# A change to a kernel

A Trainium2 kernel in raw Bass. Each change is traced through the code before it is run; then its result is given, and at the end why.

## The inputs

From the reference program:

~~~python
kernel_name = 'mk_xattn_ffn_d1_seqx_r4_236a9b'
_drawn_inputs = setup_inputs
def setup_inputs(seed: int=0):
    np.random.seed(seed)
    _w = jnp.asarray
    def _rec_inputs():
        import jax
        import jax.numpy as jnp
        _rk = jax.random.key(seed)
        x = -0.0002928 + 1 * jax.random.normal(jax.random.fold_in(_rk, 1), (2, 1024, 256), jnp.float32)
        _lenS = 1024 - jax.random.randint(jax.random.fold_in(_rk, 7), (2,), 0, max(1, 1024 // 4) + 1, jnp.int32)
        _lenS2 = 154 - jax.random.randint(jax.random.fold_in(_rk, 8), (2,), 0, max(1, 154 // 4) + 1, jnp.int32)
        _ctx_1024P = jax.random.normal(jax.random.fold_in(_rk, 11), (2, 16, 256), jnp.float32)
        _ctx_1024c = jax.random.dirichlet(jax.random.fold_in(_rk, 511), 0.3 * jnp.ones((16,), jnp.float32), (2, 154))
        _ctx_1024t = jnp.einsum('bsk,bkd->bsd', _ctx_1024c, _ctx_1024P)
        _ctx_1024t = _ctx_1024t * jax.lax.rsqrt(jnp.mean(jnp.square(_ctx_1024t)) + 1e-12) * 0.953939
        ctx_1024 = 0.000227908 + 0.99994 * (_ctx_1024t + 0.3 * jax.random.normal(jax.random.fold_in(_rk, 611), (2, 154, 256), jnp.float32))
        return (x, ctx_1024)
    x, ctx_1024 = _rec_inputs()
    def _L0_xattn_setup():
        import jax, jax.numpy as jnp
        import numpy as np
        HEADS = 16
        key = jax.random.key(seed)
        ks = jax.random.split(key, 6)
        b, n, m, dim = (2, 512, 128, 256)
        s = dim ** (-0.5)
        return {'x': jax.random.normal(ks[0], (b, n, dim), jnp.float32), 'mem': jax.random.normal(ks[1], (b, m, dim), jnp.float32), 'Wq': jax.random.normal(ks[2], (dim, dim), jnp.float32) * s, 'Wkv': jax.random.normal(ks[3], (dim, 2 * dim), jnp.float32) * s, 'Wout': jax.random.normal(ks[4], (dim, dim), jnp.float32) * s, 'bout': jnp.zeros((dim,), jnp.float32)}
    _L0_xattn_all = _L0_xattn_setup()
    _L0_xattn_in = {k: v for k, v in _L0_xattn_all.items() if k in ('Wq', 'Wkv', 'Wout', 'bout')}
    del _L0_xattn_all
    def _L0_ffn_setup():
        import jax, jax.numpy as jnp
        import numpy as np
        key = jax.random.key(seed)
        k0, k1, k2, k3 = jax.random.split(key, 4)
        B, S, D, F, E = (8, 512, 256, 512, 8)
        x = jax.random.normal(k0, (B, S, D), dtype=jnp.float32)
        Wg = jax.random.normal(k1, (D, E), dtype=jnp.float32) * 0.02
        W1 = jax.random.normal(k2, (E, D, F), dtype=jnp.float32) * 0.02
        W2 = jax.random.normal(k3, (E, F, D), dtype=jnp.float32) * 0.02
        return {'x': x, 'Wg': Wg, 'W1': W1, 'W2': W2}
    _L0_ffn_all = _L0_ffn_setup()
    _L0_ffn_in = {k: v for k, v in _L0_ffn_all.items() if k in ('Wg', 'W1', 'W2')}
    del _L0_ffn_all
    return {'x': x, 'ctx_1024': ctx_1024, 'L0_xattn_Wq': _L0_xattn_in['Wq'], 'L0_xattn_Wkv': _L0_xattn_in['Wkv'], 'L0_xattn_Wout': _L0_xattn_in['Wout'], 'L0_xattn_bout': _L0_xattn_in['bout'], 'L0_ffn_Wg': _L0_ffn_in['Wg'], 'L0_ffn_W1': _L0_ffn_in['W1'], 'L0_ffn_W2': _L0_ffn_in['W2']}
def setup_inputs(seed=0):
    import zlib
    import numpy as np
    out = dict(_drawn_inputs(seed))
    spreads = {'L0_xattn_bout': (0.0, 0.1)}
    factors = {'L0_ffn_Wg': 4.095, 'L0_ffn_W1': 3.907, 'L0_ffn_W2': 3.83}
    for name, (base, spread) in spreads.items():
        noise = np.random.default_rng([zlib.crc32(name.encode()), seed]).standard_normal(out[name].shape)
        drawn = base * np.exp(spread * noise) if base else spread * noise
        out[name] = jnp.asarray(drawn.astype(out[name].dtype))
    for name, factor in factors.items():
        out[name] = (out[name] * factor).astype(out[name].dtype)
    return out
~~~

## The kernel

This version passes the check below. Parts that the changes do not touch are left out, as marked.

~~~python
from contextlib import ExitStack
import concourse.bass as bass
from concourse import mybir
F32 = mybir.dt.float32
BF16 = mybir.dt.bfloat16
I32 = mybir.dt.int32
U32 = mybir.dt.uint32
ALU = mybir.AluOpType
ACT = mybir.ActivationFunctionType
AX = mybir.AxisListType
P = 128
NB = 2
S = 1024
M = 154
D = 256
KT = D // P
H = 16
HD = D // H
NG = 4
GH = H // NG
J = M + S
JT = -(-J // P)
JP = JT * P
QT = S // P
T = NB * S
TT = T // P
E = 8
F = 512
FT = F // P
CAP = T // E
NS = (T + E * (P - 1)) // P + 1
SCALE = float(HD) ** -0.5
EPS = 1e-5
NPROD = 6
QPART = [0, 0, 1, 1, 0, 2]
KPART = [0, 1, 0, 1, 2, 0]
LAG = 8
NPIECES = 3
XW = 2 * D
RING = 4
NS = -(-NS // RING) * RING
NS_MOST = (T // P + E // 2) // RING * RING
NOWHERE = 1 << 20
KROWS = NPROD * HD
SROWS = KROWS + 2
VC = 32
SAFE = 40.0
NEG = -1.0e30
def first_query(t):
    return max(0, t * P - M)
STEP_TILES = [[0], [1], [2], [3, 8, 9], [4, 7], [5, 6]]
assert sorted(sum(STEP_TILES, [])) == list(range(JT))
STEPS = []
# ... lines 54 to 60 left out
NSTEP = len(STEPS)
def max_pieces(qt):
    width, out = M + P * (qt + 1), []
    while width > 0:
        n = min(512, width)
        out.append((width - n, n))
        width -= n
    return out[::-1]
NPIECE = sum(len(max_pieces(qt)) for qt in range(QT))
def split_at_bank(c0, c1):
    out = []
    while c0 < c1:
        c = min(c1, (c0 // 512 + 1) * 512)
        out.append((c0, c))
        c0 = c
    return out
def halves(pieces):
    cut = min(range(1, len(pieces)), key=lambda i: abs(sum(p[2] - p[1] for p in pieces[:i]) - sum(p[2] - p[1] for p in pieces[i:])))
    return pieces[:cut], pieces[cut:]
VALUE_PIECES = [halves(sorted(((t, a, z, c0 - q0) for (t, q0, c0) in step for (a, z) in split_at_bank(q0, S)),
                              key=lambda p: -p[1])) for step in STEPS]
def xattn_ffn(nc, x, ctx, Wq, Wkv, Wout, bout, Wg, W1, W2, out, rows_d, qd, kd, force_shift=False):
    es = ExitStack()
    with es:
        def sb(name, shape, dt=F32):
            return es.enter_context(nc.sbuf_tensor(name, shape, dt))
        def sem(name):
            return es.enter_context(nc.semaphore(name))
# ... lines 89 to 92 left out
        VN = NB * JT * D
        v_all = wts[:, E * KT * F + E * FT * D - VN:].rearrange("p (b t n) -> p b t n", b=NB, t=JT)
        E_EARLY = (E * FT * D - VN) // (FT * D)
# ... lines 96 to 119 left out
        rows = flat[:, :].rearrange("p (t n) -> p t n", t=TT)
# ... lines 121 to 132 left out
        ident = sb("ident", [P, P])
# ... lines 134 to 138 left out
        before = sb("before", [P, P], BF16)
# ... lines 140 to 155 left out
        ps = es.enter_context(nc.psum_tensor("ps", [P, 4096], F32))
        def bank(i):
            return ps[:, 512 * i:512 * i + 512]
# ... lines 159 to 180 left out
        dve_step = sem("dve_step")
# ... lines 182 to 217 left out
        xn2_done = sem("xn2_done")
        xt2_ready = sem("xt2_ready")
        xt2_done = sem("xt2_done")
# ... lines 221 to 225 left out
        cnt_done = sem("cnt_done")
        tot_ready = sem("tot_ready")
        sel_done = sem("sel_done")
# ... lines 229 to 244 left out
        def jobs_of(b):
            jobs = [("t", b, q4, k) for q4 in range(2) for k in range(KT)] + [("c", b)]
            for m in range(KT):
                jobs += [("q", b, m, n0, 512) for n0 in range(0, S, 512)]
                jobs += [("k", b, m, n0, min(512, J - n0)) for n0 in range(0, J, 512)]
            return jobs + [("v", b, t) for t in range(0, JT, 2)]
        JOBS = jobs_of(0) + jobs_of(1)
        NBK = 7
        QK = [n for n, j in enumerate(JOBS) if j[0] in "qk"]
        TR = [n for n, j in enumerate(JOBS) if j[0] in "tc"]
        VJ = [n for n, j in enumerate(JOBS) if j[0] == "v"]
        PER_HALF = 5
        PER_B = PER_HALF * KT
        def stores(slot, n):
            return len([i for i in range(n) if i % NPIECES == slot])
        work_at = [0]
        def work(n):
            a = mid[:, work_at[0]:work_at[0] + n]
            work_at[0] += n
            assert work_at[0] <= NB * NG * S
            return a
# ... lines 266 to 274 left out
        xt2_sb = piece_f[:, 4 * D:6 * D].rearrange("p (a n) -> p a n", a=2)
        w1c_sb = [piece_f[:, i * KT * F:(i + 1) * KT * F] for i in range(2)]
        TE = TT * E
        route = [[v_st[i][:, :, :, :].rearrange("p t h c -> p (t h c)"), 0] for i in range(2)]
        def rwork(i, n):
            buf, at = route[i]
            route[i][1] += n
            assert route[i][1] <= JT * GH * VC
            return buf[:, at:at + n]
        r_probs = rwork(0, TE)
        r_max = rwork(0, TT)
        r_PT = rwork(0, P)
        r_junk = rwork(0, P)
        r_eq = rwork(0, P)
        r_sel = rwork(0, P)
# ... lines 290 to 295 left out
        r_exp = rwork(1, NS)
        r_i128 = rwork(1, 16)
        r_e8 = rwork(1, E)
        r_nt = rwork(1, E)
        r_end = rwork(1, E)
        r_pos = rwork(1, TT)
        r_any = rwork(1, TT)
        r_gate = rwork(1, TT)
        r_tx = rwork(1, NS * E)
        r_ge = [rwork(1, P) for _ in range(2)]
        r_hotb = rwork(1, TE // 2).bitcast(BF16)
        r_posi = sb("r_posi", [P, 2, TT], I32)
        r_posf = sb("r_posf", [P, 2, TT])
        tok1 = sb("tok1", [P, TT])
        slot_tok = sb("slot_tok", [P, NS], U32)
        slot_gate = sb("slot_gate", [P, NS])
        nowhere = sb("nowhere", [P, NS])
        more = sb("more", [P, 1], I32)
        take_ix = [sb(f"take_ix{i}", [P, 1], U32) for i in range(RING)]
        give_ix = [sb(f"give_ix{i}", [P, 1], U32) for i in range(RING)]
        zero1 = sb("zero1", [P, 1], U32)
        r_texp = sb("r_texp", [P, NS], I32)
        ROUNDS = 15
        jint = sb("jint", [P, 4], I32)
        digit = sb("digit", [P, ROUNDS, 4], I32)
        cand = sb("cand", [P, 4], I32)
        mstep = sb("mstep", [P, 1], I32)
        ndig = sb("ndig", [P, 4])
        cnt_b = sb("cnt_b", [P, 4], BF16)
        lim = sb("lim", [P, 2])
        warm = sb("warm", [1, 1])
        rec = sb("rec", [P, 2, H])
        tok = sb("tok", [P, TT], I32)
        slot_no = sb("slot_no", [P, NS], I32)
        blk = es.enter_context(nc.Block())
        @blk.sync
        def _(sp):
            xr = x.rearrange("b (t p) d -> p (b t) d", p=P)
            n = TT // 4
            for i in range(4):
                sp.dma_start(xres[:, i * n:(i + 1) * n, :], xr[:, i * n:(i + 1) * n, :]).then_inc(x_in[i], 16)
                if i == 1:
                    sp.dma_start(wq_sb[:, :, :], Wq.rearrange("(k p) n -> p k n", p=P)).then_inc(w_in, 16)
                    sp.dma_start(wkv_sb[:, :, :], Wkv.rearrange("(k p) n -> p k n", p=P)).then_inc(w_in, 16)
# ... lines 340 to 342 left out
            def store_pieces(i0, i1):
                for i in range(i0, i1):
                    kind, b, m, n0, w = JOBS[QK[i]]
                    sp.wait_ge(mid_done, i + 1)
                    sp.wait_ge(low_done, i + 1)
                    dst = (qd if kind == "q" else kd)[b, m, :, :, n0:n0 + w]
                    sp.dma_start(dst.rearrange("c p n -> p c n"), piece[:, i % NPIECES, :, 0:w]).then_inc(qk_out[i % NPIECES], 16)
            def stage(pa, b, m):
                for c in range(NPROD):
                    for st, src, part, w in ((q_st, qd, QPART, S), (k_st, kd, KPART, J)):
                        sp.dma_start(st[pa][HD * c:HD * c + HD, :, 0:w],
                                     src[bass.ds(b, 1), bass.ds(m, 1), part[c], GH * HD * pa:GH * HD * (pa + 1), :]
                                     .rearrange("b m (r d) n -> d (b m r) n", d=HD)).then_inc(qk_in[pa], 16)
# ... lines 356 to 370 left out
            def shift_rows(pa, g0):
                sp.wait_ge(flag_done, g0 // (2 * KT) + 1)
                fl = sp.value_load(flag[0:1, bass.ds(g0 // (2 * KT), 1)], min_val=0, max_val=1)
                with sp.If(fl > 0):
                    sp.wait_ge(shT_ask[pa], g0 // 2 + 1)
                    for r in range(GH):
                        sp.dma_start(q_st[pa][KROWS:SROWS, r, :], shiftT[2 * r:2 * r + 2, :]).then_inc(sh_in[pa], 16)
# ... lines 378 to 390 left out
            for c in range(TT // 4):
                sp.wait_ge(xn2_done, 4 * c + 4)
                sp.dma_start(rows_d.rearrange("(t p) n -> p t n", p=P)[:, 4 * c:4 * c + 4, :],
                             rows[:, 4 * c:4 * c + 4, :]).then_inc(rows_sent, 16)
            for u in range(RING):
                sp.wait_ge(sent[u], 16 * (NS_MOST // RING))
# ... lines 397 to 402 left out
        def _(pool):
            pool.dma_start(ctx_sb[:, :, 0, :], ctx[:, 0:P, :].rearrange("b p d -> p b d")).then_inc(ctx_in, 16)
            pool.dma_start(ctx_sb[0:M - P, :, 1, :], ctx[:, P:M, :].rearrange("b p d -> p b d")).then_inc(ctx_in, 16)
            nc.gpsimd.memset(ident[:, :], 0.0).then_inc(ident_made, 1)
            pool.wait_ge(ident_made, 1)
            nc.gpsimd.affine_select(out=ident[:, :], in_=ident[:, :], compare_op=ALU.not_equal, fill=1.0,
                                    base=0, pattern=[[-1, P]], channel_multiplier=1).then_inc(ident_made, 1)
            nc.gpsimd.iota(icol, pattern=[[1, P]], base=0, channel_multiplier=0).then_inc(iota_made, 1)
            nc.gpsimd.iota(irow[:, :], pattern=[[0, 1]], base=0, channel_multiplier=1).then_inc(iota_made, 1)
            nc.gpsimd.iota(jint[:, :], pattern=[[1, 4]], base=0, channel_multiplier=0).then_inc(iota_made, 1)
            nc.gpsimd.iota(tok[:, :], pattern=[[P, TT]], base=1, channel_multiplier=1).then_inc(iota_made, 1)
            nc.gpsimd.iota(slot_no[:, :], pattern=[[P, NS]], base=NOWHERE, channel_multiplier=1).then_inc(iota_made, 1)
# ... lines 415 to 439 left out
            def over_partitions(b):
                pool.wait_ge(bound_done, b + 1)
                nc.gpsimd.partition_all_reduce(ball[:, b:b + 1], bmax[:, b:b + 1], P, bass.bass_isa.ReduceOp.max).then_inc(all_max, 1)
            def load_v(pa, b, m):
                g = 2 * m + pa
                nc.gpsimd.tensor_copy(v_st[pa][:, :, :, 0:HD],
                                      v_all[:, bass.ds(b, 1), :, bass.ds(g * (GH * HD), GH * HD)]
                                      .rearrange("p b t (h c) -> p (b t) h c", h=GH)).then_inc(v_in, 1)
# ... lines 448 to 471 left out
            def take(u, k, at):
                nc.gpsimd.tensor_tensor(take_ix[u][:, :], slot_tok[:, bass.ds(k, 1)], zero1[:, :], ALU.add).then_inc(took, 1)
                pool.wait_ge(took, at)
                pool.sem_inc(index_there, 1)
                pool.indirect_dma_start(xs_sb[u], None, rows_d[:, :], bass.IndirectOffsetOnAxis(take_ix[u][:, :], 0),
                                        bounds_check=T - 1, oob_is_err=False).then_inc(xs_in[u], 16)
            out_rows = out.rearrange("b s d -> (b s) d")
            def give(u, k, at):
                pool.wait_ge(fy_done, k + 1 + 2)
                nc.gpsimd.tensor_tensor(give_ix[u][:, :], slot_tok[:, bass.ds(k, 1)], zero1[:, :], ALU.add).then_inc(took, 1)
                pool.wait_ge(took, at)
                pool.sem_inc(index_there, 1)
                pool.indirect_dma_start(out_rows, bass.IndirectOffsetOnAxis(give_ix[u][:, :], 0), y_sb[u], None,
                                        bounds_check=T - 1, oob_is_err=False).then_inc(sent[u], 16)
# ... lines 486 to 511 left out
        def _(act):
            def root(c):
                act.wait_ge(ve_done, c + 1)
                nc.scalar.activation(rstd[:, 4 * c:4 * c + 4], ve[:, 4 * c:4 * c + 4], ACT.Sqrt).then_inc(sqrt_done, 1)
# ... lines 516 to 518 left out
            for jn, job in enumerate(JOBS):
                act.wait_ge(proj_ready, jn + 1)
                bk, b = bank(jn % NBK), job[1]
                if job[0] == "t":
                    q4, k = job[2], job[3]
                    nc.scalar.copy(xcT[:, b, k, M + 512 * q4:M + 512 * q4 + 512], bk).then_inc(tr_done, 1)
                elif job[0] == "c":
                    nc.scalar.copy(xcT[:, b, :, 0:M], bk[:, 0:KT * M].rearrange("p (k n) -> p k n", k=KT)).then_inc(tr_done, 1)
                    if b == 0:
                        root(2)
                        root(3)
                elif job[0] == "v":
                    nc.scalar.copy(v_all[:, b, job[2]:job[2] + 2, :], bk.rearrange("p (t n) -> p t n", t=2)).then_inc(vcopy_done, 1)
                else:
                    w, sl = job[4], nqk % NPIECES
                    if nqk >= NPIECES:
                        act.wait_ge(qk_out[sl], 16 * (nqk // NPIECES))
                    nc.scalar.copy(piece[:, sl, 0, 0:w], bk[:, 0:w]).then_inc(hi_done, 1)
                    if nqk >= 2:
                        act.wait_ge(norm_ready, nqk - 1)
                    nc.scalar.activation(sq[:, nqk % 2, 0:w], bk[:, 0:w], ACT.Square).then_inc(sq_done, 1)
                    nqk += 1
            def exps(g0):
                for s in range(NSTEP):
                    c0 = STEPS[s][0][2]
                    c1 = STEPS[s][-1][2] + S - STEPS[s][-1][1]
                    for r in range(GH):
                        act.wait_ge(st_ready, (g0 * NSTEP + s) * GH + r + 1)
                        if r == 0:
                            act.wait_ge(pv_done, g0 * NSTEP + s + 1)
                        nc.scalar.activation(pbuf[:, s % 2, r, c0:c1], st_ps[r % 2][:, c0:c1], ACT.Exp,
                                             scale=SCALE).then_inc(exp_done, 1)
# ... lines 551 to 554 left out
            for t in range(TT + LAG + 1):
                if t >= 1 and t <= TT:
                    act.wait_ge(ont_ready, t)
                    if t >= 3:
                        act.wait_ge(wo_ready, t - 2)
                    nc.scalar.copy(onT_sb[:, (t - 1) % 2, :], bank(2 + (t - 1) % 2)[:, 0:D]).then_inc(ont_done, 1)
                if t >= 2 and (t - 2) % 4 == 3 and t - 2 < TT:
                    c = (t - 2) // 4
                    act.wait_ge(ve2_done, c + 1)
                    nc.scalar.activation(rstd[:, 4 * c:4 * c + 4], ve[:, 4 * c:4 * c + 4], ACT.Sqrt).then_inc(sqrt2_done, 1)
                u = t - LAG
                if 0 <= u < TT:
                    act.wait_ge(xt2_ready, u + 1)
                    if u >= 2:
                        act.wait_ge(lg_ready, u - 1)
                    nc.scalar.copy(xt2_sb[:, u % 2, :], bank(6)[:, 0:D]).then_inc(xt2_done, 1)
            act.wait_ge(lsub_done, 1)
            nc.scalar.activation(r_probs, r_probs, ACT.Exp).then_inc(lexp_done, 1)
            act.sem_inc(fx_done, 2)
            act.sem_inc(fg_done, 2)
            nc.scalar.activation(warm[:, :], rstd[0:1, 0:1], ACT.Gelu)
            act.wait_ge(texp_done, 2)
            act.wait_ge(w1_in, 16 * E)
            def ffn_w(pa, k):
                e = act.value_load(r_texp[0:1, bass.ds(k, 1)], min_val=0, max_val=E - 1)
                act.wait_ge(fh_ready, k + 1)
                nc.scalar.copy(w1c_sb[pa], w1_sb[:, bass.ds(e * (KT * F), KT * F)]).then_inc(fw_done, 1)
            def ffn_x(pa, k):
                act.wait_ge(fx_ready, k + 1)
                act.wait_ge(fh_ready, k + 1)
                nc.scalar.copy(xT_sb[pa], bank(pa)[:, 0:D]).then_inc(fx_done, 1)
            def ffn_h(pa, k):
                act.wait_ge(fh_ready, k + 1 + 2)
                act.wait_ge(fy_ready, k + 1)
                nc.scalar.activation(hT_sb[pa], bank(2 + pa), ACT.Gelu).then_inc(fg_done, 1)
            def tiles(k, last):
                for u in range(RING):
                    nxt = u < RING - 1 or not last
                    if nxt:
                        ffn_w((u + 1) % 2, k + u + 1)
                    ffn_h(u % 2, k + u)
                    if nxt:
                        ffn_x((u + 1) % 2, k + u + 1)
# ... lines 598 to 609 left out
        def _(pe):
# ... lines 611 to 614 left out
            def norms(i):
                w = JOBS[QK[i]][4]
                pe.wait_ge(sq_done, i + 1)
                if i >= 1:
                    pe.wait_ge(norm_done, i)
                nc.tensor.matmul(bank(7)[:, 0:w], heads[:, :], sq[:, i % 2, 0:w], start=True, stop=True).then_inc(norm_ready, 1)
            normed = 0
            for jn, job in enumerate(JOBS):
# ... lines 623 to 652 left out
                else:
                    m, n0, w = job[2:]
                    pe.wait_ge(w_in, 32)
                    pe.wait_ge(tr_done, len(TR) // 2 * (b + 1))
                    for k in range(KT):
                        w_ap = (wq_sb if job[0] == "q" else wkv_sb)[:, k, m * P:(m + 1) * P]
# ... lines 659 to 668 left out
            pe.wait_ge(lo_done, len(QK))
            pe.wait_ge(norm_done, len(QK))
            pe.wait_ge(low_done, len(QK))
            def scores(pa, s, r, g0):
                pe.wait_ge(exp_done, (g0 * NSTEP + s) * GH + r + 1)
                for (t, q0, c0) in STEPS[s]:
                    for (a, z) in split_at_bank(c0, c0 + S - q0):
                        last = nc.tensor.matmul(st_ps[r % 2][:, a:z], k_st[pa][:, r, t * P:(t + 1) * P],
                                                q_st[pa][:, r, q0 + a - c0:q0 + z - c0], start=True, stop=True)
                last.then_inc(st_ready, 1)
            def values(pa, s, g0, half):
                pieces = VALUE_PIECES[s][half]
                if s == 0:
# ... lines 682 to 693 left out
            def maxima(pa, g0):
# ... lines 695 to 714 left out
                pe.wait_ge(sh_in[pa], g0 // 2 * (16 * GH) + 16 * GH)
            def values_before(half, pa, s, g0, before_g):
                if s > 0:
                    values(pa, s - 1, g0, half)
                elif before_g is not None:
                    values(1 - pa, NSTEP - 1, before_g, half)
# ... lines 721 to 742 left out
            def rows_out(t):
                if t >= 2:
                    pe.wait_ge(on_done, t - 1)
                for g in range(NG):
                    last = nc.tensor.transpose(bank(t % 2)[:, g * P:(g + 1) * P],
                                               oT[:, t // QT, g, (t % QT) * P:(t % QT + 1) * P], ident[:, :])
                last.then_inc(ot_ready, 1)
            def back(t):
                pe.wait_ge(on_done, t + 1)
                if t >= 2:
                    pe.wait_ge(ont_done, t - 1)
                for k in range(KT):
                    last = nc.tensor.transpose(bank(2 + t % 2)[:, k * P:(k + 1) * P], on_sb[:, t % 2, k * P:(k + 1) * P], ident[:, :])
                last.then_inc(ont_ready, 1)
            def wout(t):
                pe.wait_ge(ont_done, t + 1)
                if t >= 2:
                    pe.wait_ge(x1_done, t - 1)
                for k in range(KT):
                    last = nc.tensor.matmul(bank(4 + t % 2)[:, 0:D], onT_sb[:, t % 2, k * P:(k + 1) * P], wout_sb[:, k, :],
                                            start=(k == 0), stop=(k == KT - 1))
                last.then_inc(wo_ready, 1)
            def xt2(t):
                pe.wait_ge(xn2_done, t + 1)
                if t >= 1:
                    pe.wait_ge(xt2_done, t)
                for k in range(KT):
                    last = nc.tensor.transpose(bank(6)[:, k * P:(k + 1) * P], rows[:, t, k * P:(k + 1) * P], ident[:, :])
                last.then_inc(xt2_ready, 1)
            def logits(t):
                pe.wait_ge(xt2_done, t + 1)
                for k in range(KT):
                    last = nc.tensor.matmul(bank(7)[:, t * E:(t + 1) * E], xt2_sb[:, t % 2, k * P:(k + 1) * P], wg_sb[:, k, :],
                                            start=(k == 0), stop=(k == KT - 1))
                last.then_inc(lg_ready, 1)
            for t in range(TT + LAG + 1):
                if t < TT:
                    rows_out(t)
                if 1 <= t <= TT:
                    back(t - 1)
                if 2 <= t <= TT + 1:
                    wout(t - 2)
                if 0 <= t - LAG - 1 < TT:
                    logits(t - LAG - 1)
                if 0 <= t - LAG < TT:
                    xt2(t - LAG)
            pe.wait_ge(probs_done, 1)
            nc.tensor.transpose(bank(0)[:, 0:P], r_probs, ident[:, :]).then_inc(pt_ready, 1)
            for i in range(ROUNDS):
                pe.wait_ge(cnt_done, i + 1)
                nc.tensor.matmul(bank(1)[:, 0:3], same_e[:, :], cnt_b[:, 0:3], start=True, stop=True).then_inc(tot_ready, 1)
            pe.wait_ge(cnt_done, ROUNDS + 1)
            nc.tensor.matmul(bank(1)[:, 0:1], same_e[:, :], cnt_b[:, 0:1], start=True, stop=True)
            nc.tensor.matmul(bank(2)[:, 0:1], prev_e[:, :], cnt_b[:, 1:2], start=True, stop=True).then_inc(tot_ready, 1)
            pe.wait_ge(sel_done, 1)
            nc.tensor.transpose(bank(0)[:, 0:P], r_sel, ident[:, :]).then_inc(selT_ready, 1)
            pe.wait_ge(hot_done, 1)
            nc.tensor.matmul(bank(1)[:, 0:TE], before[:, :], r_hotb, start=True, stop=True)
            nc.tensor.matmul(bank(2)[:, 0:TE], ones_b[:, :], r_hotb, start=True, stop=True).then_inc(rank_ready, 1)
            for t in range(TT):
                pe.wait_ge(tile_made, t + 1)
                last = nc.tensor.matmul(bank(3)[:, 0:2 * NS], in_tile[t % RING], hv[:, t, :, :].rearrange("p c n -> p (c n)"),
                                        start=(t == 0), stop=(t == TT - 1)).then_inc(slots_ready, 1)
            def ffn_xt(u, k, nth):
                pa = u % 2
                pe.wait_ge(xs_in[u], nth)
                pe.wait_ge(fx_done, k + 1)
                for kk in range(KT):
                    last = nc.tensor.transpose(bank(pa)[:, kk * P:(kk + 1) * P], xs_sb[u][:, kk * P:(kk + 1) * P], ident[:, :])
                last.then_inc(fx_ready, 1)
            def ffn_w1(pa, k):
                pe.wait_ge(fw_done, k + 1)
                pe.wait_ge(fx_done, k + 1 + 2)
                pe.wait_ge(fg_done, k + 1)
                for c in range(FT):
                    for kk in range(KT):
                        last = nc.tensor.matmul(bank(2 + pa)[:, c * P:(c + 1) * P],
                                                w1c_sb[pa][:, kk * F + c * P:kk * F + (c + 1) * P],
                                                xT_sb[pa][:, kk * P:(kk + 1) * P], start=(kk == 0), stop=(kk == KT - 1))
                last.then_inc(fh_ready, 1)
            def ffn_w2(pa, k):
                e = pe.value_load(r_texp[0:1, bass.ds(k, 1)], min_val=0, max_val=E - 1)
                pe.wait_ge(fg_done, k + 1 + 2)
                pe.wait_ge(fy_done, k + 1)
                for kk in range(FT):
                    last = nc.tensor.matmul(bank(6 + pa)[:, 0:D], hT_sb[pa][:, kk * P:(kk + 1) * P],
                                            w2_sb[:, bass.ds(e * (FT * D) + kk * D, D)], start=(kk == 0), stop=(kk == FT - 1))
                last.then_inc(fy_ready, 1)
            pe.wait_ge(w2_in, 16 * E)
            pe.wait_ge(texp_done, 2)
            def first(k, nth):
                ffn_xt(0, k, nth)
                ffn_w1(0, k)
                ffn_xt(1, k + 1, nth)
            def tiles(k, nth, last):
                for u in range(RING):
                    if u + 1 < RING or not last:
                        ffn_w1((u + 1) % 2, k + u + 1)
                    if u + 2 < RING or not last:
                        ffn_xt((u + 2) % RING, k + u + 2, nth if u + 2 < RING else nth + 16)
                    ffn_w2(u % 2, k + u)
# ... lines 844 to 853 left out
        def _(v):
            steps = [0]
            def seq(ins):
                steps[0] += 1
                ins.then_inc(dve_step, 1)
                v.wait_ge(dve_step, steps[0])
            v.sem_inc(o_free, 2)
            v.sem_inc(fy_done, 2)
# ... lines 862 to 864 left out
            def statistics(t, src):
                seq(nc.vector.bn_stats(stats[:, t, :], src))
                nc.vector.bn_aggr(mv[:, t, :], stats[:, t, :]).then_inc(dve_step, 1)
                steps[0] += 1
            def variances(c, done):
                v.wait_ge(dve_step, steps[0])
                nc.vector.tensor_scalar_add(ve[:, 4 * c:4 * c + 4], mv[:, 4 * c:4 * c + 4, 1], EPS).then_inc(done, 1)
            def normalise(c, rooted, src, dst, done):
                a, w = rstd[:, 4 * c:4 * c + 4], nt1[:, 4 * c:4 * c + 4]
                v.wait_ge(rooted, c + 1)
                seq(nc.vector.reciprocal(a, a))
                seq(nc.vector.tensor_tensor(w, a, a, ALU.mult))
                seq(nc.vector.tensor_tensor(w, w, ve[:, 4 * c:4 * c + 4], ALU.mult))
                seq(nc.vector.tensor_scalar(w, w, -0.5, 1.5, ALU.mult, ALU.add))
                seq(nc.vector.tensor_tensor(a, a, w, ALU.mult))
                for t in range(4 * c, 4 * c + 4):
                    nc.vector.tensor_scalar(dst(t), src(t), mv[:, t, 0:1], rstd[:, t:t + 1],
                                            ALU.subtract, ALU.mult).then_inc(done, 1)
            def stats_in(c):
                v.wait_ge(x_in[c], 16)
                for t in range(4 * c, 4 * c + 4):
                    nc.vector.bn_stats(stats[:, t, :], xres[:, t, :]).then_inc(dve_step, 1)
                    steps[0] += 1
                v.wait_ge(dve_step, steps[0])
                for t in range(4 * c, 4 * c + 4):
                    nc.vector.bn_aggr(mv[:, t, :], stats[:, t, :]).then_inc(dve_step, 1)
                    steps[0] += 1
                variances(c, ve_done)
            def rows_in(c):
                normalise(c, sqrt_done, lambda t: xres[:, t, :], lambda t: xn[:, t, :], xn_done)
# ... lines 895 to 899 left out
            def indices(op, val):
                if op is None:
                    seq(nc.vector.tensor_copy(fcol[:, :], icol))
                    seq(nc.vector.tensor_copy(frow[:, 0:1], irow[:, :]))
                else:
                    seq(nc.vector.tensor_scalar(ic2, icol, val, None, op))
                    seq(nc.vector.tensor_scalar(ir2[:, :], irow[:, :], val, None, op))
                    seq(nc.vector.tensor_copy(fcol[:, :], ic2))
                    seq(nc.vector.tensor_copy(frow[:, 0:1], ir2[:, :]))
            indices(ALU.logical_shift_right, 4)
            nc.vector.tensor_scalar(heads[:, :], fcol[:, :], frow[:, 0:1], None, ALU.is_equal).then_inc(heads_made, 1)
            v.wait_ge(heads_made, 1)
            stats_in(2)
            stats_in(3)
            def constants():
                v.wait_ge(ident_made, 2)
                nc.vector.tensor_copy(ident_b[:, :], ident[:, :]).then_inc(pad_done, 1)
                indices(ALU.bitwise_and, E - 1)
                seq(nc.vector.tensor_scalar(same_e[:, :], fcol[:, :], frow[:, 0:1], None, ALU.is_equal))
                indices(ALU.logical_shift_right, 3)
                seq(nc.vector.tensor_scalar(prev_e[:, :], fcol[:, :], frow[:, 0:1], None, ALU.is_gt))
                seq(nc.vector.tensor_tensor(prev_e[:, :], prev_e[:, :], same_e[:, :], ALU.mult))
                indices(None, 0)
                seq(nc.vector.tensor_scalar(before[:, :], fcol[:, :], frow[:, 0:1], None, ALU.is_gt))
                seq(nc.vector.tensor_scalar(seen[:, :], fcol[:, :], frow[:, 0:1], None, ALU.is_ge))
                seq(nc.vector.memset(ones_b[:, :], 1.0))
                for i in range(ROUNDS):
                    seq(nc.vector.tensor_scalar(digit[:, i, :], jint[:, :], 28 - 2 * i, None, ALU.logical_shift_left))
            def norm_max(i):
                v.wait_ge(norm_ready, i + 1)
                nc.vector.reduce_max(n2[:, i:i + 1], bank(7)[:, 0:JOBS[QK[i]][4]], AX.X).then_inc(norm_done, 1)
            def bound(b):
                v.wait_ge(norm_done, PER_B * (b + 1))
                for m in range(KT):
                    o = b * PER_B + m * PER_HALF
                    seq(nc.vector.reduce_max(bnd[:, 0:1], n2[:, o:o + 2], AX.X))
                    seq(nc.vector.reduce_max(bnd[:, 1:2], n2[:, o + 2:o + PER_HALF], AX.X))
                    seq(nc.vector.tensor_tensor(bnd[:, 2 + m:3 + m], bnd[:, 0:1], bnd[:, 1:2], ALU.mult))
                nc.vector.tensor_tensor(bmax[:, b:b + 1], bnd[:, 2:3], bnd[:, 3:4], ALU.max).then_inc(bound_done, 1)
            def set_flag(b):
                v.wait_ge(all_max, b + 1)
                limit = (SAFE / SCALE) ** 2 if not force_shift else -1.0
                nc.vector.tensor_scalar(flag[:, b:b + 1], ball[:, b:b + 1], limit, None, ALU.is_gt).then_inc(flag_done, 1)
            for i in range(len(QK)):
                if i == 1:
# ... lines 945 to 986 left out
            def masks(g0):
                for s in range(1, NSTEP):
                    for r in range(GH):
                        v.wait_ge(exp_done, (g0 * NSTEP + s) * GH + r + 1 + 2)
                        for (t, q0, c0) in STEPS[s]:
                            w = min(P, S - q0)
                            off = 0
                            if t == 1:
                                w, off = 2 * P - M, M - P
                            a = pbuf[:, s % 2, r, c0:c0 + w]
                            last = nc.vector.scalar_tensor_tensor(a, a, 3.0e38, seen[:, off:off + w], ALU.min, ALU.mult)
                        last.then_inc(mask_done, 1)
            def take_outputs(pa, g0):
                v.wait_ge(pv_done, g0 * NSTEP + NSTEP + 2)
                nc.vector.tensor_copy(
                    oT[:, bass.ds(g0 // (2 * KT), 1), bass.ds(g0 % (2 * KT), 1), :].rearrange("p b g n -> p (b g n)"),
                    o_ps[pa]).then_inc(o_free, 1)
            def group(pa, g0, before_g=None):
                fl = v.value_load(flag[0:1, bass.ds(g0 // (2 * KT), 1)], min_val=0, max_val=1)
                with v.If(fl > 0):
                    take_maxima(pa, g0)
                if before_g is not None:
                    take_outputs(1 - pa, before_g)
                masks(g0)
# ... lines 1011 to 1021 left out
            def normalise_heads(t):
                v.wait_ge(ot_ready, t + 1)
                src = bank(t % 2).rearrange("p (g c) -> p g c", c=32)
                if t >= 2:
                    v.wait_ge(ont_ready, t - 1)
                seq(nc.vector.reciprocal(rec[:, t % 2, :], src[:, :, HD]))
                nc.vector.tensor_tensor(on_sb[:, t % 2, :].rearrange("p (h c) -> p h c", c=HD), src[:, :, 0:HD],
                                        rec[:, t % 2, :, None].broadcast_to([P, H, HD]), ALU.mult).then_inc(on_done, 1)
            for t in range(TT + 2):
                if t < TT:
                    normalise_heads(t)
                u = t - 2
                if u >= 0:
                    v.wait_ge(wo_ready, u + 1)
                    nc.vector.tensor_tensor(rows[:, u, D:2 * D], xres[:, u, :], bank(4 + u % 2)[:, 0:D], ALU.add).then_inc(x1_done, 1)
                    v.wait_ge(x1_done, u + 1)
                    statistics(u, rows[:, u, D:2 * D])
# ... lines 1039 to 1054 left out
            pr = r_probs.rearrange("p (t e) -> p t e", e=E)
            seq(nc.vector.reduce_max(r_max, lg, AX.X))
            nc.vector.tensor_tensor(pr, lg, r_max[:, :, None].broadcast_to([P, TT, E]), ALU.subtract).then_inc(lsub_done, 1)
            v.wait_ge(lexp_done, 1)
            seq(nc.vector.reduce_sum(r_max, pr, AX.X))
            seq(nc.vector.reciprocal(r_max, r_max))
            nc.vector.tensor_tensor(pr, pr, r_max[:, :, None].broadcast_to([P, TT, E]), ALU.mult).then_inc(probs_done, 1)
            v.wait_ge(pt_ready, 1)
            seq(nc.vector.tensor_copy(r_PT, bank(0)[:, 0:P]))
            for i in range(ROUNDS):
                for j in range(1, 4):
                    last = nc.vector.tensor_scalar((r_ge + [r_junk])[j - 1], r_PT, cand[:, j:j + 1].bitcast(F32), 0.0, ALU.is_ge, ALU.add,
                                                   accum_out=cnt_b[:, j - 1:j])
                last.then_inc(cnt_done, 1)
                v.wait_ge(tot_ready, i + 1)
                seq(nc.vector.tensor_scalar(ndig[:, 0:3], bank(1)[:, 0:3], float(CAP) - 0.5, 0.0, ALU.is_ge, ALU.add,
                                            accum_out=ndig[:, 3:4]))
                seq(nc.vector.tensor_scalar(mstep[:, :], ndig[:, 3:4], float(1 << (28 - 2 * i)), None, ALU.mult))
                seq(nc.vector.tensor_tensor(cand[:, 0:1], cand[:, 0:1], mstep[:, :], ALU.bitwise_or))
                if i < ROUNDS - 1:
                    seq(nc.vector.tensor_tensor(cand[:, 1:4], digit[:, i + 1, 1:4], cand[:, 0:1].broadcast_to([P, 3]), ALU.bitwise_or))
            thr = cand[:, 0:1].bitcast(F32)
            seq(nc.vector.tensor_scalar(r_junk, r_PT, thr, 0.0, ALU.is_gt, ALU.add, accum_out=cnt_b[:, 0:1]))
            nc.vector.tensor_scalar(r_eq, r_PT, thr, 0.0, ALU.is_equal, ALU.add, accum_out=cnt_b[:, 1:2]).then_inc(cnt_done, 1)
            v.wait_ge(cnt_done, ROUNDS + 1)
            seq(nc.vector.tensor_tensor_scan(r_junk, r_one, r_eq, 0.0, ALU.mult, ALU.add))
            v.wait_ge(tot_ready, ROUNDS + 1)
            seq(nc.vector.tensor_copy(lim[:, 1:2], bank(2)[:, 0:1]))
            seq(nc.vector.tensor_scalar(lim[:, 0:1], bank(1)[:, 0:1], -1.0, float(CAP), ALU.mult, ALU.add))
            seq(nc.vector.tensor_tensor(lim[:, 0:1], lim[:, 0:1], lim[:, 1:2], ALU.subtract))
            seq(nc.vector.scalar_tensor_tensor(r_eq, r_junk, lim[:, 0:1], r_eq, ALU.is_le, ALU.mult))
            nc.vector.scalar_tensor_tensor(r_sel, r_PT, thr, r_eq, ALU.is_gt, ALU.add).then_inc(sel_done, 1)
            v.wait_ge(selT_ready, 1)
            t3 = r_tmp.rearrange("p (t e) -> p t e", e=E)
            h3 = r_hot.rearrange("p (t e) -> p t e", e=E)
            seq(nc.vector.tensor_copy(r_tmp, bank(0)[:, 0:P]))
            seq(nc.vector.reduce_max(r_any, t3, AX.X))
            seq(nc.vector.tensor_scalar(r_any, r_any, -1.0, 1.0, ALU.mult, ALU.add))
            seq(nc.vector.tensor_tensor(t3, t3, r_any[:, :, None].broadcast_to([P, TT, E]), ALU.add))
            seq(nc.vector.tensor_tensor(h3, t3, pr, ALU.mult))
            seq(nc.vector.scalar_tensor_tensor(r_hot, r_tmp, -1.0, r_hot, ALU.add, ALU.add))
# ... lines 1096 to 1128 left out
            for t in range(TT):
                if t >= RING:
                    v.wait_ge(slots_ready, t - RING + 1)
                nc.vector.tensor_scalar(in_tile[t % RING], fcol[:, :], r_posf[:, 0, t:t + 1], None, ALU.is_equal).then_inc(tile_made, 1)
            tx = r_tx.rearrange("p (j e) -> p j e", e=E)
            seq(nc.vector.tensor_tensor(tx, r_end[:, None, :].broadcast_to([P, NS, E]),
                                        fcol[:, 0:NS, None].broadcast_to([P, NS, E]), ALU.is_le))
            seq(nc.vector.reduce_sum(r_exp, tx, AX.X))
            nc.vector.tensor_scalar(r_texp[:, :], r_exp, float(E - 1), None, ALU.min).then_inc(texp_done, 1)
            nc.vector.tensor_scalar(more[:, :], r_end[:, E - 1:E], float(NS_MOST), None, ALU.is_gt).then_inc(texp_done, 1)
            v.wait_ge(slots_ready, TT)
            nc.vector.tensor_copy(slot_gate[:, :], bank(3)[:, NS:2 * NS]).then_inc(idx_done, 1)
            seq(nc.vector.scalar_tensor_tensor(nowhere[:, :], bank(3)[:, 0:NS], 0.0, nowhere[:, :], ALU.is_equal, ALU.mult))
            nc.vector.scalar_tensor_tensor(slot_tok[:, :], bank(3)[:, 0:NS], -1.0, nowhere[:, :], ALU.add, ALU.add).then_inc(idx_done, 1)
            def ffn_y(u, k, nth, left):
                v.wait_ge(fy_ready, k + 1 + 2)
                v.wait_ge(xs_in[u], nth)
                if left is not None:
                    v.wait_ge(sent[u], left)
                nc.vector.scalar_tensor_tensor(y_sb[u], bank(6 + u % 2)[:, 0:D], slot_gate[:, bass.ds(k, 1)], xs_sb[u][:, D:XW],
                                               ALU.mult, ALU.add).then_inc(fy_done, 1)
            for u in range(RING):
                ffn_y(u, u, 16, None)
# ... lines 1152 to 1160 left out
_INS = ["x", "ctx_1024", "L0_xattn_Wq", "L0_xattn_Wkv", "L0_xattn_Wout", "L0_xattn_bout",
        "L0_ffn_Wg", "L0_ffn_W1", "L0_ffn_W2"]
_OUTS = [((NB, S, D), "float32")]
_SCRATCH = [("token_rows", (T, XW), F32),
            ("q_cut", (NB, KT, 3, P, S), BF16),
            ("k_cut", (NB, KT, 3, P, J), BF16)]
def kernel(**inputs):
# ... lines 1168 to 1172 left out
    for name in _INS:
        a = _np.ascontiguousarray(inputs[name])
        arrays[f"in_{name}"] = a
        args.append(nc.dram_tensor(f"in_{name}", a.shape, mybir.dt.from_np(a.dtype), kind="ExternalInput").ap())
    for i, (shape, dtype) in enumerate(_OUTS):
        args.append(nc.dram_tensor(f"out_{i}", shape, mybir.dt.from_np(_np.dtype(dtype)), kind="ExternalOutput").ap())
    for name, shape, dtype in _SCRATCH:
        args.append(nc.dram_tensor(name, shape, dtype, kind="Internal").ap())
# ... lines 1181 to 1184 left out
~~~

## The check

Each version is built for the chip and then run in the instruction-level simulator with its race detector on. The run must end, and the outputs must be finite and agree with the reference within bounds. A version can fail by a data race, a semaphore race, a deadlock, NaN or inf, wrong values, a read of memory that it has not written, or a refusal by the build. The simulator fills memory that was never written with NaN and refuses most reads of bytes that still belong to an earlier tile. The race detector takes semaphore waits and drains, with what follows from them, as order. Queue order serves between TensorE's matmuls and transposes, except in the row-tile case below; on another engine it does not order a compute instruction's write after an earlier compute instruction's read, whatever the distance. It also counts as data races, when nothing orders them, two engines on one PSUM bank and 32-partition quadrant, reads included; two matmuls from different row tiles of one tiling mode into one bank and quadrant; and two Pool instructions in which different Q7 cores both read or both write the same 16 partitions, the cores being counted from each operand's start partition. A wait on an engine's compute instruction covers its earlier compute instructions. Most reads of SBUF or PSUM bytes last written under another tensor's name are refused, padding included.

## Change 1, to the kernel above

~~~diff
--- before.py
+++ after.py
@@ -5,6 +5,7 @@
 BF16 = mybir.dt.bfloat16
 I32 = mybir.dt.int32
 U32 = mybir.dt.uint32
+U16 = mybir.dt.uint16
 ALU = mybir.AluOpType
 ACT = mybir.ActivationFunctionType
 AX = mybir.AxisListType
@@ -34,7 +35,7 @@
 NPROD = 6
 QPART = [0, 0, 1, 1, 0, 2]
 KPART = [0, 1, 0, 1, 2, 0]
-LAG = 8
+LAG = 7
 NPIECES = 3
 XW = 2 * D
 RING = 4
@@ -302,7 +303,10 @@
         r_any = rwork(1, TT)
         r_gate = rwork(1, TT)
         r_tx = rwork(1, NS * E)
-        r_ge = [rwork(1, P) for _ in range(2)]
+        r_ge = [rwork(1, P // 2).bitcast(U16) for _ in range(3)]
+        r_key = [rwork(0, P // 2).bitcast(U16) for _ in range(2)]
+        r_low = rwork(1, P)
+        r_int = rwork(1, P).bitcast(I32)
         r_hotb = rwork(1, TE // 2).bitcast(BF16)
         r_posi = sb("r_posi", [P, 2, TT], I32)
         r_posf = sb("r_posf", [P, 2, TT])
@@ -315,11 +319,13 @@
         give_ix = [sb(f"give_ix{i}", [P, 1], U32) for i in range(RING)]
         zero1 = sb("zero1", [P, 1], U32)
         r_texp = sb("r_texp", [P, NS], I32)
-        ROUNDS = 15
+        LOW = 14
+        SHIFTS = [list(range(14, -1, -2)), list(range(LOW - 2, -1, -2))]
+        ROUNDS = len(SHIFTS[0]) + len(SHIFTS[1])
         jint = sb("jint", [P, 4], I32)
-        digit = sb("digit", [P, ROUNDS, 4], I32)
-        cand = sb("cand", [P, 4], I32)
-        mstep = sb("mstep", [P, 1], I32)
+        digit = sb("digit", [P, ROUNDS, 4])
+        cand = sb("cand", [P, 4])
+        nxt = sb("nxt", [P, 4])
         ndig = sb("ndig", [P, 4])
         cnt_b = sb("cnt_b", [P, 4], BF16)
         lim = sb("lim", [P, 2])
@@ -567,7 +573,7 @@
                     act.wait_ge(xt2_ready, u + 1)
                     if u >= 2:
                         act.wait_ge(lg_ready, u - 1)
-                    nc.scalar.copy(xt2_sb[:, u % 2, :], bank(6)[:, 0:D]).then_inc(xt2_done, 1)
+                    nc.scalar.copy(xt2_sb[:, u % 2, :], bank(6)[:, u % 2 * D:u % 2 * D + D]).then_inc(xt2_done, 1)
             act.wait_ge(lsub_done, 1)
             nc.scalar.activation(r_probs, r_probs, ACT.Exp).then_inc(lexp_done, 1)
             act.sem_inc(fx_done, 2)
@@ -764,10 +770,10 @@
                 last.then_inc(wo_ready, 1)
             def xt2(t):
                 pe.wait_ge(xn2_done, t + 1)
-                if t >= 1:
-                    pe.wait_ge(xt2_done, t)
+                if t >= 2:
+                    pe.wait_ge(xt2_done, t - 1)
                 for k in range(KT):
-                    last = nc.tensor.transpose(bank(6)[:, k * P:(k + 1) * P], rows[:, t, k * P:(k + 1) * P], ident[:, :])
+                    last = nc.tensor.transpose(bank(6)[:, t % 2 * D + k * P:t % 2 * D + (k + 1) * P], rows[:, t, k * P:(k + 1) * P], ident[:, :])
                 last.then_inc(xt2_ready, 1)
             def logits(t):
                 pe.wait_ge(xt2_done, t + 1)
@@ -782,10 +788,10 @@
                     back(t - 1)
                 if 2 <= t <= TT + 1:
                     wout(t - 2)
+                if 0 <= t - LAG < TT:
+                    xt2(t - LAG)
                 if 0 <= t - LAG - 1 < TT:
                     logits(t - LAG - 1)
-                if 0 <= t - LAG < TT:
-                    xt2(t - LAG)
             pe.wait_ge(probs_done, 1)
             nc.tensor.transpose(bank(0)[:, 0:P], r_probs, ident[:, :]).then_inc(pt_ready, 1)
             for i in range(ROUNDS):
@@ -923,8 +929,8 @@
                 seq(nc.vector.tensor_scalar(before[:, :], fcol[:, :], frow[:, 0:1], None, ALU.is_gt))
                 seq(nc.vector.tensor_scalar(seen[:, :], fcol[:, :], frow[:, 0:1], None, ALU.is_ge))
                 seq(nc.vector.memset(ones_b[:, :], 1.0))
-                for i in range(ROUNDS):
-                    seq(nc.vector.tensor_scalar(digit[:, i, :], jint[:, :], 28 - 2 * i, None, ALU.logical_shift_left))
+                for i, sh in enumerate(SHIFTS[0] + SHIFTS[1]):
+                    seq(nc.vector.tensor_scalar(digit[:, i, :], jint[:, :], float(1 << sh), None, ALU.mult))
             def norm_max(i):
                 v.wait_ge(norm_ready, i + 1)
                 nc.vector.reduce_max(n2[:, i:i + 1], bank(7)[:, 0:JOBS[QK[i]][4]], AX.X).then_inc(norm_done, 1)
@@ -1061,21 +1067,38 @@
             nc.vector.tensor_tensor(pr, pr, r_max[:, :, None].broadcast_to([P, TT, E]), ALU.mult).then_inc(probs_done, 1)
             v.wait_ge(pt_ready, 1)
             seq(nc.vector.tensor_copy(r_PT, bank(0)[:, 0:P]))
-            for i in range(ROUNDS):
-                for j in range(1, 4):
-                    last = nc.vector.tensor_scalar((r_ge + [r_junk])[j - 1], r_PT, cand[:, j:j + 1].bitcast(F32), 0.0, ALU.is_ge, ALU.add,
-                                                   accum_out=cnt_b[:, j - 1:j])
-                last.then_inc(cnt_done, 1)
-                v.wait_ge(tot_ready, i + 1)
-                seq(nc.vector.tensor_scalar(ndig[:, 0:3], bank(1)[:, 0:3], float(CAP) - 0.5, 0.0, ALU.is_ge, ALU.add,
-                                            accum_out=ndig[:, 3:4]))
-                seq(nc.vector.tensor_scalar(mstep[:, :], ndig[:, 3:4], float(1 << (28 - 2 * i)), None, ALU.mult))
-                seq(nc.vector.tensor_tensor(cand[:, 0:1], cand[:, 0:1], mstep[:, :], ALU.bitwise_or))
-                if i < ROUNDS - 1:
-                    seq(nc.vector.tensor_tensor(cand[:, 1:4], digit[:, i + 1, 1:4], cand[:, 0:1].broadcast_to([P, 3]), ALU.bitwise_or))
-            thr = cand[:, 0:1].bitcast(F32)
-            seq(nc.vector.tensor_scalar(r_junk, r_PT, thr, 0.0, ALU.is_gt, ALU.add, accum_out=cnt_b[:, 0:1]))
-            nc.vector.tensor_scalar(r_eq, r_PT, thr, 0.0, ALU.is_equal, ALU.add, accum_out=cnt_b[:, 1:2]).then_inc(cnt_done, 1)
+            bits = r_PT.bitcast(I32)
+            seq(nc.vector.tensor_scalar(r_int, bits, LOW, None, ALU.logical_shift_right))
+            seq(nc.vector.tensor_copy(r_key[0], r_int))
+            i = 0
+            for half, shifts in enumerate(SHIFTS):
+                if half == 1:
+                    seq(nc.vector.scalar_tensor_tensor(r_eq, r_key[0], cand[:, 0:1], r_low, ALU.is_equal, ALU.mult))
+                    seq(nc.vector.tensor_scalar(r_sel, r_key[0], cand[:, 0:1], float((1 << LOW) + 1), ALU.is_gt, ALU.mult))
+                    seq(nc.vector.tensor_tensor(r_key[1], r_sel, r_eq, ALU.add))
+                    seq(nc.vector.tensor_scalar(cand[:, :], digit[:, i, :], 1.0, None, ALU.add))
+                for n, sh in enumerate(shifts):
+                    for j in range(1, 4):
+                        last = nc.vector.tensor_scalar(r_ge[j - 1], r_key[half], cand[:, j:j + 1], 0.0, ALU.is_ge, ALU.add,
+                                                       accum_out=cnt_b[:, j - 1:j])
+                    last.then_inc(cnt_done, 1)
+                    if i == 0:
+                        seq(nc.vector.tensor_scalar(r_int, bits, (1 << LOW) - 1, None, ALU.bitwise_and))
+                        seq(nc.vector.tensor_scalar(r_low, r_int, 1.0, None, ALU.add))
+                    more_bits = n + 1 < len(shifts)
+                    if more_bits:
+                        nc.vector.tensor_scalar(nxt[:, :], digit[:, i + 1, :], cand[:, 0:1], None, ALU.add).then_inc(dve_step, 1)
+                        steps[0] += 1
+                    v.wait_ge(tot_ready, i + 1)
+                    seq(nc.vector.tensor_scalar(ndig[:, 0:3], bank(1)[:, 0:3], float(CAP) - 0.5, 0.0, ALU.is_ge, ALU.add,
+                                                accum_out=ndig[:, 3:4]))
+                    c = 4 if more_bits else 1
+                    seq(nc.vector.scalar_tensor_tensor(cand[:, 0:c], ndig[:, 3:4].broadcast_to([P, c]), float(1 << sh),
+                                                       (nxt if more_bits else cand)[:, 0:c], ALU.mult, ALU.add))
+                    i += 1
+            thr = cand[:, 0:1]
+            seq(nc.vector.tensor_scalar(r_junk, r_key[1], thr, 0.0, ALU.is_gt, ALU.add, accum_out=cnt_b[:, 0:1]))
+            nc.vector.tensor_scalar(r_eq, r_key[1], thr, 0.0, ALU.is_equal, ALU.add, accum_out=cnt_b[:, 1:2]).then_inc(cnt_done, 1)
             v.wait_ge(cnt_done, ROUNDS + 1)
             seq(nc.vector.tensor_tensor_scan(r_junk, r_one, r_eq, 0.0, ALU.mult, ALU.add))
             v.wait_ge(tot_ready, ROUNDS + 1)
@@ -1083,7 +1106,7 @@
             seq(nc.vector.tensor_scalar(lim[:, 0:1], bank(1)[:, 0:1], -1.0, float(CAP), ALU.mult, ALU.add))
             seq(nc.vector.tensor_tensor(lim[:, 0:1], lim[:, 0:1], lim[:, 1:2], ALU.subtract))
             seq(nc.vector.scalar_tensor_tensor(r_eq, r_junk, lim[:, 0:1], r_eq, ALU.is_le, ALU.mult))
-            nc.vector.scalar_tensor_tensor(r_sel, r_PT, thr, r_eq, ALU.is_gt, ALU.add).then_inc(sel_done, 1)
+            nc.vector.scalar_tensor_tensor(r_sel, r_key[1], thr, r_eq, ALU.is_gt, ALU.add).then_inc(sel_done, 1)
             v.wait_ge(selT_ready, 1)
             t3 = r_tmp.rearrange("p (t e) -> p t e", e=E)
             h3 = r_hot.rearrange("p (t e) -> p t e", e=E)
~~~

### Trace

1. The hunks, in order.
- `U16` is defined.
- `LAG` goes from 8 to 7; it sets the tail loops on TensorE and ScalarE (`xn2_done`, `xt2_ready`, `xt2_done`, `lg_ready`).
- `r_ge` becomes three uint16 views; `r_key` (two uint16 views, route 0), `r_low` and `r_int` (route 1) are new.
- `LOW`, `SHIFTS`, `ROUNDS`; `digit` and `cand` become fp32; `mstep` gives way to `nxt`.
- The ScalarE copy reads half `u % 2` of `bank(6)`.
- `xt2(t)` waits for `xt2_done >= t - 1` and writes half `t % 2` of `bank(6)`.
- `xt2` is issued before `logits` in each trip.
- `digit` is built by an fp32 multiply.
- The VectorE threshold search runs in two halves on `r_key`; semaphores `cnt_done`, `tot_ready`, `dve_step`.
- `r_sel` is computed from `r_key[1]`.

2. Route space. The limit is `JT * GH * VC` = 10 × 4 × 32 = 1280 words, as JT = ceil(1178/128) = 10. NS = (2048 + 1016)//128 + 1 = 24. Route 1, printed lines: 24 + 16 + 24 + 48 + 192 + 192 (`r_ge`) + 128 + 128 + 64 = 816, against 624 before. Route 0, printed: 128 + 16 + 512 + 128 (`r_key`) = 784. Lines 290 to 295 are left out, so the totals cannot be formed; the margins on the printed part are 464 and 496 words. The new buffers are views of `v_st`, under its name.

3. LAG = 7: can TensorE wait for an `xn2_done` that depends on its own later work? At trip t, `xt2(t - 7)` waits for `xn2_done >= t - 6`. For u = 0 (trip 7) the rows of chunk 0 need `wout(3)`, issued at trip 5, and the root that ScalarE takes when `(t - 2) % 4 == 3`, trip 5, c = 0. For u = 12 (trip 19), chunk 3 needs `wout(15)` at trip 17 and the root at ScalarE trip 17. Both precede the wait in their queues. The VectorE lines that increment `xn2_done` (1039 to 1054) are left out, so their place in the VectorE loop is not judged. The loop runs t = 0..23; `xt2(15)` falls at t = 22, `logits(15)` at t = 23, and the ScalarE copy u = 15 at t = 22. All sixteen tiles are covered.

4. Geometry of bank 6. `bank(6)` is `ps[:, 3072:3584]`, 512 fp32 columns, one 2 KiB bank. With D = 256, even tiles use columns 0..255 and odd tiles 256..511. Both halves lie in the same bank and span all 128 partitions, so all four quadrants. The Trainium skill, "PSUM — Partial Sum Buffer", states that two engines on one bank and quadrant collide even at disjoint columns, a TensorE write against a ScalarE read included, and that the guard must go by bank and quadrant, not by address.

5. Order on bank 6, first trips. ScalarE: `act.wait_ge(xt2_ready, u + 1)`, then the copy with `.then_inc(xt2_done, 1)`; `xt2_done` reaches u + 1 when copy u completes.
- TensorE trip 7: `xt2(0)` writes columns 0..255; `xt2_ready` = 1. `logits(-1)` is skipped.
- ScalarE trip 7: copy 0 reads columns 0..255 once `xt2_ready >= 1`.
- TensorE trip 8: `rows_out(8)` waits `on_done >= 7`, `back(7)` waits `on_done >= 8` and `ont_done >= 6`, `wout(6)` waits `ont_done >= 7` and `x1_done >= 5`. Then `xt2(1)` waits `xn2_done >= 2` only, since `if t >= 2` fails, and writes columns 256..511. `logits(0)`, with `pe.wait_ge(xt2_done, 1)`, now comes after it.

Does any of those waits cover copy 0? `ont_done >= 7` is the seventh `onT_sb` copy, made at ScalarE trip 7, and in that trip it stands before copy 0 (`u = t - LAG` comes last in the body). A wait covers earlier ScalarE instructions, not later ones. `on_done >= 8` comes from `normalise_heads(7)`, which waits on `ot_ready` and `ont_ready`, both TensorE semaphores. `xn2_done >= 2` follows `sqrt2_done` from ScalarE trip 5, earlier again. No chain puts copy 0 before `xt2(1)`, and copy 0 waits only for `xt2_ready >= 1`, so `xt2(1)` is not before copy 0 either. The pair is unordered on bank 6: a bank conflict.

6. Middle and last trips. Trip 12: `xt2(5)` waits `xt2_done >= 4`, copy 3; `logits(3)` at trip 11 waited for the same value. `wout(10)` waits `ont_done >= 11`, ScalarE trip 11's first instruction, ahead of copy 4 in that trip. Copy 4 reads columns 0..255 unordered with the write to 256..511. Trip 22: `xt2(15)` waits `xt2_done >= 14`, copy 13, while copy 14 is uncovered; no `wout` runs after trip 17. The conflict recurs for each tile from 1 to 15. The removed `pe.wait_ge(xt2_done, t)` and the earlier place of `logits(t - LAG - 1)` were the two lines that gave this order, and both are gone. The same-address reuse is safe: `xt2(t)` overwrites what copy t − 2 read, and `xt2_done >= t - 1` covers it.

7. Deadlock from the swap? Copy u waits `lg_ready >= u - 1`, `logits(u - 2)`, issued at trip u + 6, before `xt2(u)` at trip u + 7. `logits(u)` waits for copy u, whose inputs are already issued. No cycle forms on the printed lines. `xt2_sb[:, u % 2]` stays guarded by that `lg_ready` wait.

8. Round counts. `range(14, -1, -2)` has 8 entries, `range(12, -1, -2)` has 7, so ROUNDS = 15 and the TensorE loop matches. A probability at most 1.0 has bits at most 0x3F800000; shifted by 14 that is 65024, inside uint16 and exact in fp32. `r_key[1]` is 0, 1..16384, or 16385; second-half candidates run from 1 to 16384, so the order of keys is kept.

9. VectorE order in the search. `r_int` is read by the copy under `seq` and rewritten at i = 0 after that wait. `nxt` is written with an increment but no wait; the `seq` on `ndig` waits for the total count, which covers it before `cand` reads `nxt`. Round i + 1 rewrites `r_ge` and `cnt_b` after `tot_ready >= i + 1`, which follows `cnt_done` and the matmul's read. `r_low` is written at i = 0 and read at half 1. The first read of `cand[:, 1:4]` rests on an initialisation that is not printed; whether it suits an fp32 `cand` cannot be judged. On a uint16 output with `accum_out`, or an int32 input to an fp32 multiply in the builder, the Trainium skill does not say that it is refused. All of this runs after the tail loop.

10. Weighing. The bank 6 conflict of steps 5 and 6 holds on every schedule for the detector, as no semaphore chain orders the pair, and it is met at TensorE trip 8, before the router search. A deadlock from the unprinted `xn2_done` lines, a refusal of the uint16 operands, or the route assertion are possible but not shown by the printed lines. The forecast is a data race: the transpose in `xt2(1)` into `bank(6)` columns 256..511 against the ScalarE copy of columns 0..255.

Verdict before the run: it fails with a data race (chance of passing: 4 in 100).

### Result

The version failed with a data race.

~~~text
PsumBankConflict: PSUM bank conflict (core 0): PE WRITE(ps) and the earlier Activation READ(ps) both use PSUM bank 6, partitions 0-31, and nothing orders them: the earlier instruction is Activation instruction #266 and engine PE is only synchronized with Activation instructions through #265.
Prior Instruction I-1319 : ACT TensorCopy wait:S[xt2_ready]>=1 out=[dt.float32@piece_set+1024:[[2304, 128], [1, 256]]] in=[dt.float32@ps_set+3072:[[4096, 128], [1, 256]]]  update:S[xt2_done]++1
Current Instruction I-4030 :  PE Matmult wait:S[xn2_done]>=2 out=[dt.float32@ps_set+3328:[[4096, 128], [1, 128]]] in=[dt.float32@ident_set:[[128, 128], [1, 128]], dt.float32@pbuf_set+512:[[8192, 128], [1, 128]]] start_tensor_calc=True stop_tensor_calc=True is_transpose=True tile_size=(128, 128) tile_position=(0, 0) 
~~~

## Trying a fix

Steps 4 to 6 found it: Activation #266 is copy 0 of bank 6, PE I-4030 is `xt2(1)`, and #265 precedes copy 0. Halves of one bank stay unordered. Banks 0 to 7 are all used here, so `xt2(t)` must again wait for `xt2_done >= t`.

~~~diff
--- before.py
+++ after.py
@@ -771,6 +771,6 @@
             def xt2(t):
                 pe.wait_ge(xn2_done, t + 1)
-                if t >= 2:
-                    pe.wait_ge(xt2_done, t - 1)
+                if t >= 1:
+                    pe.wait_ge(xt2_done, t)
                 for k in range(KT):
                     last = nc.tensor.transpose(bank(6)[:, t % 2 * D + k * P:t % 2 * D + (k + 1) * P], rows[:, t, k * P:(k + 1) * P], ident[:, :])
~~~

`xt2(t)` now follows copy t - 1, and `xt2_ready` orders the other direction, so bank 6 has one engine at a time. Copy t - 1 needs only `logits(t - 3)`, from trip t + 5, so no cycle arises with `LAG` 7 and the new issue order. The left-out `xn2_done` lines, the unprinted initial `cand` and the uint16 search were hidden so far and remain the risks; the printed arithmetic supports a pass. Chance of passing: 84 in 100.

The patched version passed the check.

The run confirms that `pe.wait_ge(xt2_done, t)` clears the conflict on bank 6; the patched version was not run on a chip. It cures the fault and gives up the overlap of `xt2(t)` with copy t - 1. "Banks 0 to 7 are all used here" is false late in the loop: after `back(15)` at trip 16, banks 0 and 1 are free. "Must" is too strong as well: issuing `logits` before `xt2` again would give the same order, as `logits(t - 1)` waits for `xt2_done >= t` (not run). "Needs only" omits `xt2_ready >= t`.

## Why change 1 failed

The rule: two engines may not use one PSUM bank and quadrant unordered, even at disjoint columns; the Trainium skill, "PSUM — Partial Sum Buffer", states it. Before the change, `pe.wait_ge(xt2_done, t)` ordered the pair, and so did issuing `logits` before `xt2`.

A chip would be harmed wherever the two accesses overlap: the same page reports `PSUM_COLLISION` and mostly wrong data for the reader (not run).

The trace in hindsight. Step 5 decided it, on the geometry of step 4. The recurrence for tiles 2 to 15 in step 6 is not run.

Step 9 says "All of this runs after the tail loop", which is false for the `digit` multiply: it stands in `constants()`, which also builds the `seen` that `masks` reads during attention.

Steps 2, 3 and 9 rested on left-out lines. The patched version keeps `LAG = 7`, the new `rwork` buffers, the uint16 operands and the fp32 `cand`, so the doubts about the route assertion, a deadlock, a refusal and the initialisation are settled for the build and the simulator only. It also keeps `xt2` ahead of `logits`, so that order of issue needs no undoing once the wait is back. The trace asserted no second fault.

To carry over. When a change double-buffers a PSUM tile and relaxes the writer's wait from the previous reader to the one before, check that the two buffers share no bank and 32-partition quadrant; two column halves of one bank that share a quadrant still need the writer ordered after the latest reader.
